# Token-to-partition layout of the input loads and output stores, with an earlier start for batch 0 statistics

A Trainium2 kernel in raw Bass, reviewed for correctness before it was run.

## The reference

~~~python
import numpy as np
import jax
import jax.numpy as jnp
def _softmax(x, axis=-1):
    return jax.nn.softmax(x, axis=axis)
def _gelu(x):
    return jax.nn.gelu(x, approximate=True)
def _silu(x):
    return jax.nn.silu(x)
def _sigmoid(x):
    return jax.nn.sigmoid(x)
def _layernorm(x, axis=-1, eps=1e-05):
    m = jnp.mean(x, axis=axis, keepdims=True)
    v = jnp.var(x, axis=axis, keepdims=True)
    return (x - m) / jnp.sqrt(v + eps)
def _scatter_add(tgt, idx, src, axis=0):
    return tgt.at[idx].add(src)
def _segment_sum(src, seg, n):
    return jax.ops.segment_sum(src, seg, n)
kernel_name = 'mk_prb_d2_jaxref_r8_741ee9'
def setup_inputs(seed: int=0):
    np.random.seed(seed)
    _w = jnp.asarray
    def _L0_attn_setup():
        import jax, jax.numpy as jnp
        import numpy as np
        NUM_HEADS = 16
        def _heads(t, B, N, H, hd):
            return t.reshape(B, N, H, hd).transpose(0, 2, 1, 3)
        key = jax.random.key(seed)
        ks = jax.random.split(key, 9)
        B, N, D = (2, 256, 128)
        w = 0.02
        return {'x': jax.random.normal(ks[0], (B, N, D), dtype=jnp.float32), 'wq': jax.random.normal(ks[1], (D, D), dtype=jnp.float32) * w, 'bq': jax.random.normal(ks[2], (D,), dtype=jnp.float32) * w, 'wk': jax.random.normal(ks[3], (D, D), dtype=jnp.float32) * w, 'bk': jax.random.normal(ks[4], (D,), dtype=jnp.float32) * w, 'wv': jax.random.normal(ks[5], (D, D), dtype=jnp.float32) * w, 'bv': jax.random.normal(ks[6], (D,), dtype=jnp.float32) * w, 'wo': jax.random.normal(ks[7], (D, D), dtype=jnp.float32) * w, 'bo': jax.random.normal(ks[8], (D,), dtype=jnp.float32) * w}
    _L0_attn_in = _L0_attn_setup()
    def _L0_ffn_setup():
        import jax, jax.numpy as jnp
        import numpy as np
        B, T, C, I, E = (4, 256, 128, 352, 7)
        def _swiglu(h, w1, w2, w3):
            return jax.nn.silu(h @ w1.T) * (h @ w3.T) @ w2.T
        key = jax.random.key(seed)
        ks = jax.random.split(key, 9)
        sc_c = 1.0 / np.sqrt(C)
        sc_i = 1.0 / np.sqrt(I)
        return {'x': jax.random.normal(ks[0], (B, T, C), jnp.float32), 'router_w': jax.random.normal(ks[1], (E, C), jnp.float32) * sc_c, 'routing_bias': jnp.zeros((E,), jnp.float32), 'sw1': jax.random.normal(ks[2], (I, C), jnp.float32) * sc_c, 'sw2': jax.random.normal(ks[3], (C, I), jnp.float32) * sc_i, 'sw3': jax.random.normal(ks[4], (I, C), jnp.float32) * sc_c, 'ew1': jax.random.normal(ks[5], (E, I, C), jnp.float32) * sc_c, 'ew2': jax.random.normal(ks[6], (E, C, I), jnp.float32) * sc_i, 'ew3': jax.random.normal(ks[7], (E, I, C), jnp.float32) * sc_c}
    _L0_ffn_in = _L0_ffn_setup()
    def _L1_attn_setup():
        import math
        import jax, jax.numpy as jnp
        import numpy as np
        N_HEADS = 16
        D_EMBED = 128
        key = jax.random.key(seed)
        ks = jax.random.split(key, 5)
        b, l, d = (2, 256, D_EMBED)
        return {'x': jax.random.normal(ks[0], (b, l, d), dtype=jnp.float32), 'w_in': jax.random.normal(ks[1], (3 * d, d), dtype=jnp.float32) * 0.02, 'b_in': jax.random.normal(ks[2], (3 * d,), dtype=jnp.float32) * 0.02, 'w_out': jax.random.normal(ks[3], (d, d), dtype=jnp.float32) * 0.02, 'b_out': jax.random.normal(ks[4], (d,), dtype=jnp.float32) * 0.02}
    _L1_attn_in = _L1_attn_setup()
    def _L1_ffn_setup():
        import jax, jax.numpy as jnp
        import numpy as np
        INPUT_SIZE = 128
        OUTPUT_SIZE = 128
        key = jax.random.key(seed)
        kx, kt, kp, ktn, kpn = jax.random.split(key, 5)
        x = jax.random.normal(kx, (8, 256, INPUT_SIZE), dtype=jnp.float32)
        theta = jax.random.normal(kt, (INPUT_SIZE, OUTPUT_SIZE), dtype=jnp.float32) * 0.02
        phi = jax.random.normal(kp, (INPUT_SIZE, OUTPUT_SIZE), dtype=jnp.float32) * 0.02
        theta_noise = jax.random.normal(ktn, (INPUT_SIZE, OUTPUT_SIZE), dtype=jnp.float32) * 0.01
        phi_noise = jax.random.normal(kpn, (INPUT_SIZE, OUTPUT_SIZE), dtype=jnp.float32) * 0.01
        return {'x': x, 'theta': theta, 'phi': phi, 'theta_noise': theta_noise, 'phi_noise': phi_noise}
    _L1_ffn_in = _L1_ffn_setup()
    _d = {'L0_attn_x': _L0_attn_in['x'], 'L0_attn_wq': _L0_attn_in['wq'], 'L0_attn_bq': _L0_attn_in['bq'], 'L0_attn_wk': _L0_attn_in['wk'], 'L0_attn_bk': _L0_attn_in['bk'], 'L0_attn_wv': _L0_attn_in['wv'], 'L0_attn_bv': _L0_attn_in['bv'], 'L0_attn_wo': _L0_attn_in['wo'], 'L0_attn_bo': _L0_attn_in['bo'], 'L0_ffn_router_w': _L0_ffn_in['router_w'], 'L0_ffn_routing_bias': _L0_ffn_in['routing_bias'], 'L0_ffn_sw1': _L0_ffn_in['sw1'], 'L0_ffn_sw2': _L0_ffn_in['sw2'], 'L0_ffn_sw3': _L0_ffn_in['sw3'], 'L0_ffn_ew1': _L0_ffn_in['ew1'], 'L0_ffn_ew2': _L0_ffn_in['ew2'], 'L0_ffn_ew3': _L0_ffn_in['ew3'], 'L1_attn_w_in': _L1_attn_in['w_in'], 'L1_attn_b_in': _L1_attn_in['b_in'], 'L1_attn_w_out': _L1_attn_in['w_out'], 'L1_attn_b_out': _L1_attn_in['b_out'], 'L1_ffn_theta': _L1_ffn_in['theta'], 'L1_ffn_phi': _L1_ffn_in['phi'], 'L1_ffn_theta_noise': _L1_ffn_in['theta_noise'], 'L1_ffn_phi_noise': _L1_ffn_in['phi_noise']}
    _x0 = _d['L0_attn_x']
    _d['L0_attn_x'] = jax.random.normal(jax.random.fold_in(jax.random.key(seed), 1), (4, 1024, 128), dtype=_x0.dtype)
    del _x0
    return _d
def reference(L0_attn_x, L0_attn_wq, L0_attn_bq, L0_attn_wk, L0_attn_bk, L0_attn_wv, L0_attn_bv, L0_attn_wo, L0_attn_bo, L0_ffn_router_w, L0_ffn_routing_bias, L0_ffn_sw1, L0_ffn_sw2, L0_ffn_sw3, L0_ffn_ew1, L0_ffn_ew2, L0_ffn_ew3, L1_attn_w_in, L1_attn_b_in, L1_attn_w_out, L1_attn_b_out, L1_ffn_theta, L1_ffn_phi, L1_ffn_theta_noise, L1_ffn_phi_noise):
    def _L0_attn_ref(x, wq, bq, wk, bk, wv, bv, wo, bo):
        import jax, jax.numpy as jnp
        import numpy as np
        NUM_HEADS = 16
        def _heads(t, B, N, H, hd):
            return t.reshape(B, N, H, hd).transpose(0, 2, 1, 3)
        B, N, D = x.shape
        H = NUM_HEADS
        hd = D // H
        q = _heads(x @ wq.T + bq, B, N, H, hd)
        k = _heads(x @ wk.T + bk, B, N, H, hd)
        v = _heads(x @ wv.T + bv, B, N, H, hd)
        q2 = jnp.sum(q * q, axis=-1)
        k2 = jnp.sum(k * k, axis=-1)
        qk = jnp.einsum('bhid,bhjd->bhij', q, k)
        d2 = jnp.maximum(q2[..., :, None] + k2[..., None, :] - 2.0 * qk, 1e-12)
        attn = jax.nn.softmax(-jnp.sqrt(d2), axis=-1)
        out = jnp.einsum('bhij,bhjd->bhid', attn, v)
        out = out.transpose(0, 2, 1, 3).reshape(B, N, D)
        return out @ wo.T + bo
    def _L0_ffn_ref(x, router_w, routing_bias, sw1, sw2, sw3, ew1, ew2, ew3):
        import jax, jax.numpy as jnp
        import numpy as np
        B, T, C, I, E = (4, 256, 128, 352, 7)
        def _swiglu(h, w1, w2, w3):
            return jax.nn.silu(h @ w1.T) * (h @ w3.T) @ w2.T
        b, t, c = x.shape
        shared_out = _swiglu(x, sw1, sw2, sw3)
        logits = jnp.clip(x @ router_w.T + routing_bias, -50.0, 50.0)
        probs = jax.nn.sigmoid(logits)
        num_switched = 1
        topk_probs, topk_idx = jax.lax.top_k(probs, num_switched)
        topk_probs = jnp.clip(topk_probs, 1e-08, 1.0 - 1e-08)
        xf = x.reshape(-1, c)
        sel = topk_idx.reshape(-1)
        p = topk_probs.reshape(-1)
        switched = jnp.zeros_like(xf)
        n_experts = ew1.shape[0]
        for e in range(n_experts):
            y = _swiglu(xf, ew1[e], ew2[e], ew3[e])
            w = jnp.where(sel == e, p, 0.0)
            switched = switched + w[:, None] * y
        switched = switched.reshape(b, t, c)
        total_weight = 0.5 + topk_probs.sum(axis=-1)
        total_weight = jnp.clip(total_weight[..., None] + 1e-08, 0.5, 2.0)
        return 0.5 / total_weight * shared_out + switched / total_weight
    def _L1_attn_ref(x, w_in, b_in, w_out, b_out):
        import math
        import jax, jax.numpy as jnp
        import numpy as np
        N_HEADS = 16
        D_EMBED = 128
        b, l, d = x.shape
        h = N_HEADS
        scale = 1.0 / math.sqrt(d // h)
        x_proj = (x @ w_in.T + b_in).reshape(b, l, h, -1)
        q, k, v = jnp.split(x_proj, 3, axis=-1)
        att = jnp.einsum('blhd,bmhd->blmh', q, k) * scale
        att = jax.nn.softmax(att, axis=2)
        opt = jnp.einsum('blmh,blhd->blhd', att, v).reshape(b, l, d)
        return opt @ w_out.T + b_out
    def _L1_ffn_ref(x, theta, phi, theta_noise, phi_noise):
        import jax, jax.numpy as jnp
        import numpy as np
        INPUT_SIZE = 128
        OUTPUT_SIZE = 128
        real = jnp.einsum('bti,io->bto', x, jnp.cos(theta + theta_noise))
        imag = jnp.einsum('bti,io->bto', x, jnp.sin(phi + phi_noise))
        return jnp.sqrt(real * real + imag * imag)
    x = L0_attn_x
    xn = _layernorm(x, axis=-1)
    x = x + _L0_attn_ref(xn, L0_attn_wq, L0_attn_bq, L0_attn_wk, L0_attn_bk, L0_attn_wv, L0_attn_bv, L0_attn_wo, L0_attn_bo) + _L0_ffn_ref(xn, L0_ffn_router_w, L0_ffn_routing_bias, L0_ffn_sw1, L0_ffn_sw2, L0_ffn_sw3, L0_ffn_ew1, L0_ffn_ew2, L0_ffn_ew3)
    xn = _layernorm(x, axis=-1)
    x = x + _L1_attn_ref(xn, L1_attn_w_in, L1_attn_b_in, L1_attn_w_out, L1_attn_b_out) + _L1_ffn_ref(xn, L1_ffn_theta, L1_ffn_phi, L1_ffn_theta_noise, L1_ffn_phi_noise)
    return x
_drawn_inputs = setup_inputs
def setup_inputs(seed=0):
    import zlib
    import numpy as np
    out = dict(_drawn_inputs(seed))
    spreads = {'L0_ffn_routing_bias': (0.0, 0.1)}
    factors = {'L0_attn_wq': 8.0,
     'L0_attn_bq': 8.0,
     'L0_attn_wk': 8.0,
     'L0_attn_bk': 8.0,
     'L0_attn_wv': 8.0,
     'L0_attn_bv': 8.0,
     'L0_attn_wo': 8.0,
     'L0_attn_bo': 2.966,
     'L1_attn_b_in': 8.0,
     'L1_attn_b_out': 3.105,
     'L1_ffn_theta': 8.0,
     'L1_ffn_theta_noise': 8.0}
    for name, (base, spread) in spreads.items():
        noise = np.random.default_rng([zlib.crc32(name.encode()), seed]).standard_normal(out[name].shape)
        drawn = base * np.exp(spread * noise) if base else spread * noise
        out[name] = jnp.asarray(drawn.astype(out[name].dtype))
    for name, factor in factors.items():
        out[name] = (out[name] * factor).astype(out[name].dtype)
    return out
~~~

## The kernel before

This version passed the check below.

Parts that the change does not touch are left out, as marked.

~~~python
from contextlib import ExitStack
import concourse.bass as bass
import numpy as np
from concourse import mybir
F32 = mybir.dt.float32
BF16 = mybir.dt.bfloat16
I32 = mybir.dt.int32
U32 = mybir.dt.uint32
ALU = mybir.AluOpType
ACT = mybir.ActivationFunctionType
AX = mybir.AxisListType.X
P = 128
B, N, D = 4, 1024, 128
H = 16
HD = D // H
NT = N // P
HEADS = B * H
GROUP = 4
GROUPS = HEADS // GROUP
PER_BATCH = H // GROUP
E, I = 7, 352
NE = E + 1
EPS = 1e-5
VW = HD + 1
CH = NT
CHG = GROUP * CH
PAIRS = [(1, 0), (2, 0), (0, 0), (0, 1), (0, 2), (1, 1)]
PART_ROWS = [[slice(0, 3), slice(3, 6, 2), slice(4, 5)], [slice(2, 5), slice(0, 6, 5), slice(1, 2)]]
SUM_ROW = len(PAIRS) * HD
ROWS = SUM_ROW + 6
SIDES = [slice(0, 64), slice(64, 128)]
SCALE1 = float(1.0 / np.sqrt(HD))
LIMITS = [1296.0, 80.0]
GRAM = D + 16.0
JOBS = 7
SHARED = B * NT
PAIRS_OF_JOBS = (JOBS + 1) // 2
FIRST_JOBS, LAST_JOBS = 3, 12
TILES = JOBS * (LAST_JOBS - FIRST_JOBS + 1)
PLACES = TILES - SHARED
assert PLACES >= SHARED + E - 1
CLEARS = [(0, 20), (20, PLACES)]
ROUTED_JOBS = FIRST_JOBS + SHARED // JOBS
LAST_PARTS = [(0, 4), (4, 6), (6, 8)]
def sum_by_act(n, i):
    s = n % H * NT + i
    return n < HEADS - H and 12 <= s < 124 and s % 5 == 1 or n >= HEADS - GROUP and i >= LAST_PARTS[-1][0]
LAST_GROUP = (H - GROUP) * NT
def tile_at(b, s):
    if b < B - 1 or s < LAST_GROUP:
        return b * H + s // NT, s % NT
    s -= LAST_GROUP
    lo, hi = next((lo, hi) for lo, hi in LAST_PARTS if s < GROUP * hi)
    head, i = divmod(s - GROUP * lo, hi - lo)
    return HEADS - GROUP + head, lo + i
FOLDS = [0]
for tile_number in range(HEADS * NT):
    FOLDS.append(FOLDS[-1] + (not sum_by_act(*tile_at(*divmod(tile_number, H * NT)))))
RING = 3
AUX = 3
NEWTON, NEWTON_PLACE = 448, 1
NEWTON_ROUNDS = [7, 8, 9, 10, 11, 12, 13, 15]
NEWTON_BITS = 1597463174.0
PACKS = {
    "early": {"full": {"wq0": D, "wk0": D, "wv0": D, "blk": 64, "rw": E, "bq0": 1, "bk0": 1},
              "rows": {"bv0": D}},
    "fixed": {"full": {"ident": P, "desc": E}, "rows": {"rb": E}},
    "late": {"full": {"wo0": D, "wq1": D, "wk1": D, "wv1": D, "wo1": D, "bq1": 1, "bk1": 1},
             "rows": {"bo0": D, "bv1": D, "bo1": D}},
    "limit": {"full": {"gq1": D, "gk1": D, "heads": D, "hq1": 1, "hk1": 1}},
}
TWO_PI = [6.28125, 0.0019350051879882812, 3.0199159819e-07]
MAGIC = 12582912.0
HALVES = [slice(0, 512), slice(512, 1024)]
# ... lines 75 to 84 left out
class Order:
# ... lines 86 to 112 left out
    def all_free(self, eng):
        for slot, turn in enumerate(self.turn):
            if turn:
                eng.wait_ge(self.free[slot], turn)
def build(nc, d):
    with ExitStack() as ctx, ExitStack() as scores_ctx, ExitStack() as room:
        left = lambda n, s, t=F32: ctx.enter_context(nc.sbuf_tensor(n, s, t))
        right = lambda n, s, t=F32: room.enter_context(nc.sbuf_tensor(n, s, t, side="right"))
        sem = lambda n: nc.alloc_semaphore(name=n)
# ... lines 122 to 144 left out
        scores = lambda n, s, t=F32: scores_ctx.enter_context(nc.sbuf_tensor(n, s, t))
        S = [scores(f"scores{i}", [P, CH * N]) for i in range(GROUP - 1)]
        with ExitStack() as own:
            setup = lambda n, s, t=F32: own.enter_context(nc.sbuf_tensor(n, s, t))
# ... lines 149 to 155 left out
        with ExitStack() as own:
            late_room = lambda n, s, t=F32: own.enter_context(nc.sbuf_tensor(n, s, t))
            EX = [late_room(f"exp{i}", [P, 2, N]) for i in range(NT // 2)]
            X = [None] + [late_room(f"X{b}", [P, NT, D]) for b in range(1, B)]
# ... lines 160 to 162 left out
        early = packed("early", right)
        x0 = [right(f"x0_{i}", [P, NT, D]) for i in range(2)]
        xt0, qf0, kf0 = right("xt0", [P, N]), right("qf0", [P, N]), right("kf0", [P, N])
        qp0, kp0 = right("qp0", [P, 3, N], BF16), right("kp0", [P, 3, N], BF16)
# ... lines 167 to 187 left out
        room.close()
        flat = lambda tile: tile[:, :, :].rearrange("p t c -> p (t c)")
        xn1, xt1, qf1, kf1 = at, att_t, flat(ysh), flat(yro)
        ri = at[:, :, :].rearrange("p (t a) c -> p t a c", a=2)
        psum = lambda c, n, s: c.enter_context(nc.psum_tensor(n, s, F32))
# ... lines 193 to 205 left out
        ring_free = [sem(f"ring_free{i}") for i in range(RING + 1)]
        x_in, x_half = [sem(f"x_in{i}") for i in range(2)], sem("x_half")
        xg_stored = [sem(f"xg_stored{i}") for i in range(2)]
        var_ready, std_ready, xn_ready = (sem(n) for n in ("var_ready", "std_ready", "xn_ready"))
# ... lines 210 to 227 left out
        w_in, w_rest, xj_in, h1_done, gate_done, tanh_done, part_done, hid_done, y_out, y_stored = (
            sem("j_" + n) for n in ("w_in", "w_rest", "xj_in", "h1_done", "gate_done", "tanh_done", "part_done",
                                    "hid_done", "y_out", "y_stored"))
        late_in, X_in, at_in, ysh_in, yro_in = (sem("b_" + n) for n in ("late_in", "X_in", "at_in", "ysh_in", "yro_in"))
        shared_added, routed_added, var1, std1, xn1_ready = (
            sem("b_" + n) for n in ("shared_added", "routed_added", "var", "std", "xn"))
        q_split1, k_split1, q_stored1, k_stored1, v1_out, mixed, mag_half = (
            sem("b_" + n) for n in ("q_split", "k_split", "q_stored", "k_stored", "v", "mixed", "mag_half"))
        zeroed1, exp1_done, summed, inv_done, w_done, weighed = (
            sem("a1_" + n) for n in ("zeroed", "exp", "summed", "inv", "w", "weighed"))
        stk1_in = [sem(f"stk1_in{i}") for i in range(GROUP)]
        mag_root, mag_added, f_added, out_done = (sem("f_" + n) for n in ("mag_root", "mag_added", "added", "out"))
        g_in, g_s, g_copied, g_root, g_max, g_exp, g_turn, g_pt, g_pv, g_rd, g_att, g_out, g_slot = (
            sem("g_" + n) for n in ("in", "s", "copied", "root", "max", "exp", "turn", "pt", "pv", "rd", "att",
                                    "out", "slot"))
        g1_in, g1_s, g1_max, g1_neg, g1_exp, g1_free = (
            sem("g1_" + n) for n in ("in", "s", "max", "neg", "exp", "free"))
        Q, K = 0, 1
        first_order = Order([ring_full, aux_full], ring_free, [*(r[:] for r in ring), aux[:]])
        rows_of = lambda name, lo, n: d[name][lo:lo + n, :].rearrange("(t p) c -> p t c", p=P)
        def load_tokens(sp, o, b):
            if b >= 2:
                sp.wait_ge(xg_stored[b % 2], 16 * (b // 2))
                o.emptied(sp, ("turn0", b - 2))
            sp.dma_start(x0[b % 2][:, :, :], rows_of("x", b * N, N)).then_inc(x_in[b % 2], 16)
        def load_first_tokens(sp):
            for i, done in enumerate((x_in[0], x_half)):
                sp.dma_start(x0[0][:, 4 * i:4 * i + 4, :], rows_of("x", i * 4 * P, 4 * P)).then_inc(done, 16)
        def store_tokens(sp, b):
            sp.wait_ge(xn_ready, NT * (b + 1))
            sp.dma_start(rows_of("xg", b * N, N), x0[b % 2][:, :, :]).then_inc(xg_stored[b % 2], 16)
        def store_stack(sp, layer, side, parts, b, done, lo=0, hi=P):
            dst = d[f"stack{layer}"][b * D + lo:b * D + hi]
            for part in range(3):
                store_part(sp, dst, side, parts, part, done, lo, hi)
        def store_part(sp, dst, side, parts, part, done, lo, hi):
            sp.dma_start(dst[:, PART_ROWS[side][part], side, :], bcast(parts[lo:hi, part, :], 1, 3 - part)
                         ).then_inc(done, 16)
        def store_sums(sp, b, done, lo=0, hi=H):
            sum_rows = d["sums0"][b * H + lo:b * H + hi]
            sp.dma_start(sum_rows[:, 0:3, 0, :], sump[lo:hi, :, :]).then_inc(done, 16)
            sp.dma_start(sum_rows[:, 3:6, 1, :], sump[32 + lo:32 + hi, :, :]).then_inc(done, 16)
        def store_first(sp):
            dst, n = d["stack0"], GROUP * HD
# ... lines 272 to 287 left out
            sp.wait_ge(sum_half, 1)
            store_first_sums(slice(0, 2))
            sp.wait_ge(sump_ready, 1)
            store_first_sums(slice(2, 3))
        def store_prepared_q(sp, b):
            sp.wait_ge(q_split, b + 1)
# ... lines 294 to 308 left out
        def pe_turn0(pe, o, b):
            tile = o.begin(pe, ("turn0", b))
            for t in range(NT):
                pe.wait_ge(xn_ready, NT * b + t + 1)
                mm = nc.tensor.transpose(tile[:, t * P:(t + 1) * P], x0[b % 2][:, t, :], ident)
                if b == 0 and t == 3:
                    mm.then_inc(turn_half, 1)
# ... lines 316 to 334 left out
        def pe_sums0(pe, o, b):
            tile = o.begin(pe, ("sums0", b))
            if b:
                pe.wait_ge(sq_ready, b)
            for i, cols in enumerate(HALVES[::-1]):
                if b == 0:
                    pe.wait_ge(squares, i + 1)
                nc.tensor.matmul(tile[0:32, cols], early["blk"][:, 0:32], sq[:, cols], start=True, stop=True)
            for i, cols in enumerate(HALVES):
                if b == 0:
                    pe.wait_ge(squares, i + 3)
                mm = nc.tensor.matmul(tile[32:64, cols], early["blk"][:, 32:64], sk[:, cols], start=True, stop=True)
            mm.then_inc(ring_full, 1)
        def dve_stats0(dve, chain, b, t):
            if t == 0:
                dve.wait_ge(x_in[b % 2], 16 * (b // 2 + 1))
                if b:
                    dve.wait_ge(xn_ready, NT * b)
            if t == 4 and b == 0:
                dve.wait_ge(x_half, 16)
            st = nc.vector.bn_stats(stats[:, t, :], x0[b % 2][:, t, :])
            if t == NT - 1:
                chain.step(st)
        def dve_variance(dve, chain, ready):
# ... lines 359 to 363 left out
            nc.vector.tensor_scalar(mv[:, :, 1], mv[:, :, 1], EPS, None, ALU.add).then_inc(ready, 1)
        def pool_deviation(pool, n, ready, done):
            pool.wait_ge(ready, n + 1)
            nc.gpsimd.tensor_tensor(rstd[:], mv[:, :, 1], power.to_broadcast([P, NT]), ALU.pow).then_inc(done, 1)
        def normalise0(eng, which, b):
            eng.wait_ge(std_ready, b + 1)
            for t in range(NT):
                which.tensor_scalar(x0[b % 2][:, t, :], x0[b % 2][:, t, :], mv[:, t, 0:1], rstd[:, t:t + 1],
                                    ALU.subtract, ALU.mult).then_inc(xn_ready, 1)
        def dve_keep_turned0(dve, o, b):
# ... lines 374 to 394 left out
        def dve_keep_sums0(dve, o, b):
            tile = o.filled(dve, ("sums0", b))
            dve.wait_ge(sump_ready, b)
            nc.vector.tensor_copy(sums[:], tile[0:64, :]).then_inc(o.release(("sums0", b)), 1)
        def pool_split0(pool, chain, f, parts, done):
            chain.step(nc.gpsimd.tensor_copy(parts[:, 0, :], f))
            chain.wait()
# ... lines 402 to 404 left out
            chain.wait()
            nc.gpsimd.tensor_tensor(parts[:, 2, :], f, parts[:, 1, :], ALU.subtract).then_inc(done, 1)
        def pool_qk0(pool, o, chain, b):
            o.emptied(pool, ("sums0", b - 1))
# ... lines 409 to 461 left out
        def dve_first(dve, o, chain):
# ... lines 463 to 480 left out
            nc.vector.tensor_tensor(sump[:, 2, :], sums[:], sump[:, 1, :], ALU.subtract).then_inc(sump_ready, 1)
        def load_stack0(sp, n, slot, done):
            for side in SIDES:
                load_half_stack0(sp, n, side, slot, done)
        def load_half_stack0(eng, n, side, slot, done):
            load_parts0(eng, n, side, slot, done)
            load_sums0(eng, n, side, slot, done)
        def load_parts0(eng, n, side, slot, done):
            eng.dma_start(stk0[slot][side.start:side.start + SUM_ROW],
                          d["stack0"][n * HD:(n + 1) * HD].rearrange("e r s t -> (e r) s t")).then_inc(done, 16)
        def load_sums0(eng, n, side, slot, done):
            eng.dma_start(stk0[slot][side.start + SUM_ROW:side.start + ROWS], d["sums0"][n]).then_inc(done, 16)
        def load_first_stack(eng, n):
            eng.wait_ge(zeroed, 2)
# ... lines 495 to 581 left out
        def act_root(act, o, group, place):
            o.emptied(act, ("qk", group, place, CH - 1))
            part = S[place][:, 2 * NEWTON if by_newton(group, place) else 0:CH * N]
            nc.scalar.activation(part, part, ACT.Sqrt).then_inc(root_done, 1)
        def act_first_pairs(act, o, place, lo, hi, done):
            for j in range(lo + 1, hi, 2):
                o.emptied(act, ("qk", 0, place, j))
                part = S[place][:, (j - 1) * N:(j + 1) * N]
                root = nc.scalar.activation(part, part, ACT.Sqrt)
            root.then_inc(done, 1)
        def act_first_roots(act, o):
            half = S[0][:, 0:CH // 2 * N]
# ... lines 594 to 620 left out
        TOK = B * NT
        r_room = w2[:, 1:NE, :, :].rearrange("p e k c -> p (e k c)")
        r_end = [0]
        def part(rows, *shape):
            begin, r_end[0] = r_end[0], r_end[0] + int(np.prod(shape))
            assert r_end[0] <= (NE - 1) * 3 * D
# ... lines 627 to 749 left out
        def load_own_tokens(sp):
            sp.dma_start(tokens.rearrange("p (t c) -> p t c", c=D), rows_of("xg", 0, B * N)).then_inc(tok_in, 16)
        def pool_scatter(pool, part):
            if part == 0:
# ... lines 754 to 840 left out
        def dve_keep_hidden(dve, o, v, i):
            tile = o.filled(dve, ("hidden", v, i))
            pair = slice(2 * i, min(2 * i + 2, JOBS))
            nc.vector.tensor_copy(ht[:, pair, :], tile.rearrange("p (j w) -> p j w", w=512)[:, 0:pair.stop - pair.start, 0:3 * P]
                                  ).then_inc(o.release(("hidden", v, i)), 1)
        def dve_keep_down(dve, o, v):
            tile = o.filled(dve, ("down", v))
            dve.wait_ge(y_stored, 16 * (v - FIRST_JOBS))
            nc.vector.tensor_copy(yj[:, :, :], tile[:, 0:JOBS * P].rearrange("p (j c) -> p j c", c=D)
                                  ).then_inc(o.release(("down", v)), 1)
        def pool_store_jobs(pool, o, v):
            o.emptied(pool, ("down", v))
            first = (v - FIRST_JOBS) * JOBS
            pool.dma_start(d["yg"][first * P:(first + JOBS) * P, :].rearrange("(j p) c -> p j c", p=P),
                           yj[:, :, :]).then_inc(y_stored, 16)
        Y_ALL = 16 * (LAST_JOBS - FIRST_JOBS + 1)
        def load_late(sp):
            sp.dma_start(late["full"][:], d["late_full"]).then_inc(late_in, 16)
            sp.dma_start(late["rows"][:], d["late_rows"].to_broadcast([P, 3 * D])).then_inc(late_in, 16)
            sp.dma_start(cs[:], d["cs"]).then_inc(late_in, 16)
        def load_residual(sp, b):
            sp.dma_start(X[b][:, :, :], rows_of("x", b * N, N)).then_inc(X_in, 16)
        def load_attention(sp, b):
            if b:
                sp.wait_ge(mag_half, 2 * b)
            for g in range(PER_BATCH):
                sp.dma_start(at[:, :, g * 32:(g + 1) * 32], d["att0"][b * PER_BATCH + g].rearrange("(t p) c -> p t c", p=P)
                             ).then_inc(at_in, 16)
        def load_shared(sp, b):
            if b:
                sp.wait_ge(q_split1, b)
            sp.dma_start(ysh[:, :, :], rows_of("yg", b * N, N)).then_inc(ysh_in, 16)
        def pool_gather(pool, b):
            if b:
                pool.wait_ge(k_split1, b)
            for t in range(b * NT, (b + 1) * NT):
                pool.indirect_dma_start(
# ... lines 878 to 909 left out
        def dve_add_att(dve, o, b):
            tile = o.filled(dve, ("awo", b))
            dve.wait_ge(X_in, 16 * (b + 1))
            nc.vector.tensor_tensor(X[b][:, :, :], X[b][:, :, :], tile.rearrange("p (t c) -> p t c", c=D), ALU.add
                                    ).then_inc(o.release(("awo", b)), 1)
# ... lines 915 to 1025 left out
        def wait_prepared1(sp, b):
            sp.wait_ge(q_stored1, 48 * (b + 1))
            sp.wait_ge(k_stored1, 48 * (b + 1))
        def load_stack1(sp, n, done):
            sp.dma_start(stk1[n % GROUP][0:SUM_ROW], d["stack1"][n * HD:(n + 1) * HD].rearrange("e r s t -> (e r) s t")
                         ).then_inc(done, 16)
        def scores1(out, place, i):
            for cols in HALVES:
# ... lines 1034 to 1058 left out
        def dve_fold(dve, o, b, s):
            (n, i), k = tile_at(b, s), s % NT
            o.emptied(dve, ("qk1", n, i))
            if not sum_by_act(n, i):
                tile = EX[k // 2]
                nc.vector.scalar_tensor_tensor(
                    out=tile[:, k % 2, 0:N // 2], in0=tile[:, k % 2, 0:N // 2], scalar=1.0,
                    in1=tile[:, k % 2, N // 2:N], op0=ALU.mult, op1=ALU.add,
                    accum_out=den[n // GROUP % 2][:, n % GROUP, i:i + 1]).then_inc(summed, 1)
        def dve_weigh(dve, u, part, number, sums_ready, count):
            side, b, blocks = u % 2, u // PER_BATCH, slice(*part)
            weights, sums_of = wsum[side][:, :, blocks], den[side][:, :, blocks]
            dve.wait_ge(sums_ready, count)
            nc.vector.reciprocal(weights, sums_of).then_inc(inv_done, 1)
            dve.wait_ge(inv_done, number)
            nc.vector.tensor_tensor(weights, weights, sums_of, ALU.mult).then_inc(w_done, 1)
            dve.wait_ge(w_done, number)
            vals = V1[b][:, blocks, u % PER_BATCH * 32:(u % PER_BATCH + 1) * 32].rearrange("p t (h e) -> p t h e", e=HD)
            nc.vector.tensor_tensor(vals, vals, bcast(weights.rearrange("p h t -> p t h"), 3, HD), ALU.mult
                                    ).then_inc(weighed, 1)
        def dve_weigh_last(dve, number):
            lo, hi = LAST_PARTS[number]
            dve_weigh(dve, GROUPS - 1, (lo, hi), GROUPS + number, summed,
                      FOLDS[(B - 1) * H * NT + LAST_GROUP + GROUP * hi])
        def pe_turn_end(pe, o, b, slot):
# ... lines 1084 to 1106 left out
        def dve_add_end(dve, o, b):
            tile = o.filled(dve, ("fwo", b))
            nc.vector.tensor_tensor(X[b][:, :, :], X[b][:, :, :], tile.rearrange("p (t c) -> p t c", c=D),
                                    ALU.add).then_inc(o.release(("fwo", b)), 1)
        def pe_turn_last(pe, o, number, slot):
            lo, hi = LAST_PARTS[number]
            tile = o.begin(pe, ("fturn", B - 1, number), slot)
            pe.wait_ge(weighed, PER_BATCH * B + number)
            for t in range(lo, hi):
                mm = nc.tensor.transpose(tile[:, (t - lo) * P:(t - lo + 1) * P], V1[B - 1][:, t, :], ident)
                if t == hi - 3:
                    yield
            mm.then_inc(o.fills(("fturn", B - 1, number)), 1)
            yield
        def dve_keep_last(dve, o, number):
            lo, hi = LAST_PARTS[number]
            tile = o.filled(dve, ("fturn", B - 1, number))
            nc.vector.tensor_copy(fatt[:, lo * P:hi * P], tile[:, 0:(hi - lo) * P]
                                  ).then_inc(o.release(("fturn", B - 1, number)), 1)
        def pe_project_last(pe, o, number, slot):
            lo, hi = LAST_PARTS[number]
            tile = o.begin(pe, ("fwo", B - 1, number), slot)
            add_bias(tile, "bo1", hi - lo)
            yield
            o.emptied(pe, ("fturn", B - 1, number))
            for t in range(lo, hi):
                mm = nc.tensor.matmul(tile[:, (t - lo) * P:(t - lo + 1) * P], fatt[:, t * P:(t + 1) * P], late["wo1"],
                                      start=False, stop=(t == hi - 1))
                if t < hi - 1:
                    yield
            mm.then_inc(o.fills(("fwo", B - 1, number)), 1)
            yield
        def dve_add_last(dve, o, number):
            lo, hi = LAST_PARTS[number]
            tile = o.filled(dve, ("fwo", B - 1, number))
            tokens_of = X[B - 1][:, lo:hi, :]
            nc.vector.tensor_tensor(tokens_of, tokens_of, tile[:, 0:(hi - lo) * P].rearrange("p (t c) -> p t c", c=D),
                                    ALU.add).then_inc(o.release(("fwo", B - 1, number)), 1)
        def store_last(sp, number):
            lo, hi = ((B - 1) * N + t * P for t in LAST_PARTS[number])
            sp.dma_start(d["out"][lo:hi, :].rearrange("(t p) c -> p t c", p=P),
                         X[B - 1][:, slice(*LAST_PARTS[number]), :]).then_inc(out_done, 16)
        def act_magnitudes(act):
            for b in range(B):
                act.wait_ge(mag_half, 2 * (b + 1))
                nc.scalar.activation(mag[b][:, :, :], mag[b][:, :, :], ACT.Sqrt).then_inc(mag_root, 1)
        def pool_add_magnitudes(pool, o, b, after_end):
            pool.wait_ge(mag_root, b + 1)
            if after_end:
                o.emptied(pool, ("fwo", b))
            else:
                pool.wait_ge(xn1_ready, NT * (b + 1))
            nc.gpsimd.tensor_tensor(X[b][:, :, :], X[b][:, :, :], mag[b][:, :, :], ALU.add).then_inc(mag_added, 1)
        def store_result(sp, b):
            sp.dma_start(d["out"][b * N:(b + 1) * N, :].rearrange("(t p) c -> p t c", p=P), X[b][:, :, :]
                         ).then_inc(out_done, 16)
        def general0(eng, which):
            if which == "dve":
                eng.sem_inc(g_att, 1)
            if which == "pool":
                eng.sem_inc(g_slot, 1)
            with eng.Fori(0, GROUPS) as u:
                with eng.Fori(0, GROUP) as h:
                    n = u * GROUP + h
                    if which == "sp":
                        eng.wait_ge(g_att, NT * n + 1)
                        eng.wait_ge(zeroed, 2)
                        eng.dma_start(stk0[0][0:SUM_ROW], d["stack0"][bass.ds(n * HD, HD)]
                                      .rearrange("e r s t -> (e r) s t")).then_inc(g_in, 16)
                        eng.dma_start(stk0[0][SUM_ROW:ROWS], d["sums0"][bass.ds(n, 1)]
                                      .rearrange("o r s t -> (o r) s t")).then_inc(g_in, 16)
# ... lines 1178 to 1257 left out
        SUMS_AT, EXPERTS_AT = {1: CHG - 1, 2: 8, 3: 8}, 8
        CHOOSE_ROUND, PLACE_ROUND = FIRST_JOBS, FIRST_JOBS + 1
        ATT1_ROUND, ADD1_ROUND, TURN1_ROUND = LAST_JOBS + 1, LAST_JOBS + 2, GROUPS - 1
        LAST_VALUES_AT = [3, 3, 4, 5, 6, 8, 9, 10]
        LAST_OUT_AT, LAST_TURN_AT, LAST_DIVIDE_AT = 10, 14, 13
        FTURN_AT, ATURN_AT, AWO_AT, FWO_AT = 10, 18, 26, 36
# ... lines 1264 to 1266 left out
        WEIGH_LAST_AT = [LAST_GROUP + GROUP * hi for _, hi in LAST_PARTS[:-1]]
        TURN_LAST_AT, KEEP_LAST_AT = [WEIGH_LAST_AT[0] + 4, H * NT - 2], [WEIGH_LAST_AT[0] + 5, H * NT - 4]
        WO_LAST_AT, ADD_LAST_AT = WEIGH_LAST_AT[0] + 8, [H * NT - 6, H * NT - 2]
# ... lines 1270 to 1314 left out
        def _(pe):
            o = first_order
            pe.wait_ge(early_in, 16)
            tile = o.begin(pe, ("gram", 0))
            for i, w in enumerate((early["wq0"], early["wk0"], limit["gq1"], limit["gk1"])):
                if i == 2:
                    pe.wait_ge(limit_in, 16)
# ... lines 1322 to 1371 left out
            def fast(pe):
# ... lines 1373 to 1423 left out
                for b in range(B):
                    for s in range(H * NT):
# ... lines 1426 to 1441 left out
                        if b + 1 < B:
# ... lines 1443 to 1466 left out
                            if V1_AT <= s < V1_AT + 4:
                                next(value)
                            for i, start in enumerate(MIX_AT):
                                if s == start:
                                    mix = pe_mix(pe, o, b + 1, i, AUX)
# ... lines 1472 to 1477 left out
                                if s in (TURN_LAST_AT[i], TURN_LAST_AT[i] + 1 - i):
                                    next(turn_last)
                            if s == WO_LAST_AT:
                                project_last = pe_project_last(pe, o, 0, AUX)
                            if WO_LAST_AT <= s < WO_LAST_AT + 5:
                                next(project_last)
                at_once(pe_project_last(pe, o, 1, None))
                at_once(pe_turn_last(pe, o, 2, None))
                at_once(pe_project_last(pe, o, 2, None))
            general_order, fast_order = o.again(), o.again()
            orders.extend([general_order, fast_order])
            by_guard(pe, general, fast)
        general_order, fast_order = orders
        @block.sync
        def _(sp):
            load_first_tokens(sp)
            sp.dma_start(fixed["full"][:], d["fixed_full"]).then_inc(fixed_in, 16)
            load_tokens(sp, first_order, 1)
            sp.wait_ge(ones_made, 1)
            for side, row in ((0, 0), (1, 3)):
                sp.dma_start(d["sums0"][:, row:row + 3, 1 - side, :],
                             ones_rows[:].rearrange("n (r t) -> n r t", r=3)).then_inc(ones_stored, 16)
            store_first(sp)
            load_first_stack(sp, 0)
            def general(sp):
                o = general_order
                load_first_stack(sp, 1)
                for n in range(2, GROUP):
                    o.filled(sp, ("qk", 0, n - 2, CH - 1))
                    load_stack0(sp, n, n % 2, stk_in[n % 2])
                store_tokens(sp, 0)
# ... lines 1509 to 1544 left out
                for b in range(B):
                    sp.wait_ge(mag_added, b + 1)
                    store_result(sp, b)
                sp.wait_ge(out_done, 16 * B)
            def fast(sp):
                o = fast_order
# ... lines 1551 to 1611 left out
                for n in range(HEADS - GROUP):
# ... lines 1613 to 1621 left out
                        store_prepared_k1(sp, b + 1)
                    o.filled(sp, ("qk1", n, NT - 1))
                    if b == B - 1 and STORE_RESULT_HEAD <= h < STORE_RESULT_HEAD + B - 1:
                        sp.wait_ge(mag_added, h - STORE_RESULT_HEAD + 1)
                        store_result(sp, h - STORE_RESULT_HEAD)
                    if (n + GROUP) % H == 0:
                        wait_prepared1(sp, b + 1)
                    load_stack1(sp, n + GROUP, stk1_in[n % GROUP])
                for i in range(len(LAST_PARTS)):
                    o.emptied(sp, ("fwo", B - 1, i))
                    store_last(sp, i)
                sp.wait_ge(out_done, 16 * (B - 1 + len(LAST_PARTS)))
            by_guard(sp, general, fast)
        @block.scalar
        def _(act):
            act.dma_start(early["full"][:], d["early_full"]).then_inc(early_in, 16)
            act.dma_start(limit["full"][:], d["limit_full"]).then_inc(limit_in, 16)
            for i, (a, b) in enumerate((("theta", "theta_noise"), ("phi", "phi_noise"))):
                act.dma_start(ang[:, i, :], d[a]).then_inc(angles_in, 16)
                act.dma_start(noise[:, i, :], d[b]).then_inc(angles_in, 16)
            act_first(act, first_order)
            def sines(act):
                act.wait_ge(reduced, 1)
                nc.scalar.activation(cs0[:].rearrange("p (a c) -> p a c", a=2), ang[:, :, :], ACT.Sin
                                     ).then_inc(trig_done, 1)
            def general(act):
                sines(act)
                general0(act, "act")
                act_odds(act)
                for v in range(FIRST_JOBS, LAST_JOBS + 1):
                    act_tanh(act, general_order, v)
# ... lines 1653 to 1678 left out
        def _(pool):
            rows = early["rows"]
            pool.dma_start(rows[:], d["early_rows"].to_broadcast([P, rows.shape[1]])).then_inc(rows_in, 16)
            rows = fixed["rows"]
            pool.dma_start(rows[:], d["fixed_rows"].to_broadcast([P, rows.shape[1]])).then_inc(rows_in, 16)
            nc.gpsimd.memset(power, -0.5).then_inc(pool_steps, 1)
            nc.gpsimd.memset(ones_rows[:], 1.0).then_inc(ones_made, 1)
# ... lines 1686 to 1780 left out
                    pool_add_magnitudes(pool, o, b, b < B - 1)
            by_guard(pool, general, fast)
        @block.vector
        def _(dve):
            chain = Chain(dve, dve_steps)
            nc.vector.memset(ones_col, 1.0)
            nc.vector.memset(expert[:], 0)
            nc.vector.memset(zeros, 0.0).then_inc(filled_const, 1)
            for i in range(2):
                nc.vector.memset(pvb[i][:], 0.0)
            nc.vector.memset(vt[:].rearrange("p h t w -> p (h t) w")[:, :, HD], 1.0).then_inc(filled_const, 2)
            def measure0(chain, b):
                for t in range(NT):
                    dve_stats0(dve, chain, b, t)
                dve_variance(dve, chain, var_ready)
            dve.wait_ge(early_in, 16)
            dve.wait_ge(limit_in, 16)
            for i, biases in enumerate((early["full"][:, -2:], limit["full"][:, -2:])):
                size = nc.vector.scalar_tensor_tensor(out=sizes[:, 2 * i:2 * i + 2], in0=biases, scalar=-1.0, in1=biases,
                                                      op0=ALU.mult, op1=ALU.max)
            size.then_inc(held, 1)
            dve.wait_ge(gram_half, 1)
            nc.vector.tensor_scalar(early["wq0"], early["wq0"], -2.0, None, ALU.mult)
            nc.vector.tensor_scalar(bq0s, early["bq0"], -2.0, None, ALU.mult).then_inc(scaled, 1)
            measure0(chain, 0)
            dve.wait_ge(root_first, 1)
            nc.vector.reciprocal(rstd[:], rstd[:]).then_inc(std_ready, 1)
            normalise0(dve, nc.vector, 0)
            tile = first_order.filled(dve, ("gram", 0))
            nc.vector.scalar_tensor_tensor(out=bias_part[:], in0=tile[:, 512:516], scalar=1.0 / 16.0, in1=sizes[:],
                                           op0=ALU.mult, op1=ALU.mult)
            nc.vector.tensor_copy(masked[:], tile[:, 0:4 * P]).then_inc(first_order.release(("gram", 0)), 1)
            first_order.emptied(dve, ("gram", 0))
            chain.step(nc.vector.scalar_tensor_tensor(out=masked[:], in0=masked[:], scalar=-1.0, in1=masked[:],
                                                      op0=ALU.mult, op1=ALU.max))
            chain.wait()
            for i in range(4):
                piece = masked[:, i * P:(i + 1) * P]
                g = nc.vector.scalar_tensor_tensor(out=piece, in0=piece, scalar=1.0, in1=limit["heads"],
                                                   op0=ALU.mult, op1=ALU.mult, accum_out=row_sums[:, i:i + 1])
# ... lines 1821 to 1824 left out
            for layer in range(2):
                cols = slice(2 * layer, 2 * layer + 2)
                fits = nc.vector.tensor_scalar(within[:, cols], row_sums[:, cols], GRAM, LIMITS[layer], ALU.mult,
                                               ALU.is_le)
            fits.then_inc(held, 1)
            measure0(chain, 1)
            dve_first_q(dve, first_order)
            tile = first_order.filled(dve, ("count", 0))
# ... lines 1833 to 1844 left out
            dve_keep_turned0(dve, fast_order, 1)
            done = chain.count
            def project0(o, b):
                if b > 1:
# ... lines 1849 to 1872 left out
            def general(dve):
                o, chain = general_order, Chain(dve, dve_steps, done)
                for b in range(1, B):
                    if b > 1:
                        measure0(chain, b)
                    project0(o, b)
                    dve_keep_sums0(dve, o, b)
# ... lines 1880 to 1904 left out
            def fast(dve):
                o, chain = fast_order, Chain(dve, dve_steps, done)
                for r in range(GROUPS):
                    for s in range(CHG) if r else ():
# ... lines 1909 to 1918 left out
                    if r == 0:
                        measure0(chain, 2)
                    if r < B - 1:
                        project0(o, r + 1)
                        if r == 1:
                            measure0(chain, 3)
                        if r == B - 2:
                            dve_clip(dve, o)
# ... lines 1927 to 2003 left out
def kernel(L0_attn_x, L0_attn_wq, L0_attn_bq, L0_attn_wk, L0_attn_bk, L0_attn_wv, L0_attn_bv,
# ... lines 2005 to 2051 left out
    d = {n: nc.dram_tensor(f"in_{n}", a.shape, F32, kind="ExternalInput").ap() for n, a in arrays.items()}
    for layer in "01":
        d["stack" + layer] = nc.dram_tensor("stack" + layer, (HEADS * HD, len(PAIRS), 2, N), BF16,
                                            kind="Internal").ap()
    d["sums0"] = nc.dram_tensor("sum_rows0", (HEADS, 6, 2, N), BF16, kind="Internal").ap()
    for n in ("xg", "yg"):
        d[n] = nc.dram_tensor(n, (TILES * P, D), F32, kind="Internal").ap()
    d["cs"] = nc.dram_tensor("cs_rows", (P, 2 * D), F32, kind="Internal").ap()
    d["v0"] = nc.dram_tensor("v0", (HEADS, P, NT * VW), F32, kind="Internal").ap()
    d["att0"] = nc.dram_tensor("att0", (GROUPS, N, GROUP * HD), F32, kind="Internal").ap()
    d["out"] = nc.dram_tensor("out", (B * N, D), F32, kind="ExternalOutput").ap()
# ... lines 2063 to 2066 left out
~~~

## The change

Each partition should take eight consecutive tokens, so that a batch moves between DRAM and SBUF in runs of 4 KiB per partition instead of rows of 512 bytes. The same `tokens_of` view serves the loads of `x`, the residual loads and the stores of `out`, while the scratch tensors keep their own order. The two halves of batch 0 are issued from SP and ACT side by side, and the vector engine measures batch 0 before it waits for the weights.

~~~diff
--- before.py
+++ after.py
@@ -244,16 +244,17 @@
             sem("g1_" + n) for n in ("in", "s", "max", "neg", "exp", "free"))
         Q, K = 0, 1
         first_order = Order([ring_full, aux_full], ring_free, [*(r[:] for r in ring), aux[:]])
         rows_of = lambda name, lo, n: d[name][lo:lo + n, :].rearrange("(t p) c -> p t c", p=P)
+        tokens_of = lambda name, b: d[name][b * N:(b + 1) * N, :].rearrange("(p t) c -> p t c", t=NT)
         def load_tokens(sp, o, b):
             if b >= 2:
                 sp.wait_ge(xg_stored[b % 2], 16 * (b // 2))
                 o.emptied(sp, ("turn0", b - 2))
-            sp.dma_start(x0[b % 2][:, :, :], rows_of("x", b * N, N)).then_inc(x_in[b % 2], 16)
-        def load_first_tokens(sp):
-            for i, done in enumerate((x_in[0], x_half)):
-                sp.dma_start(x0[0][:, 4 * i:4 * i + 4, :], rows_of("x", i * 4 * P, 4 * P)).then_inc(done, 16)
+            sp.dma_start(x0[b % 2][:, :, :], tokens_of("x", b)).then_inc(x_in[b % 2], 16)
+        def load_first_tokens(eng, i):
+            eng.dma_start(x0[0][:, 4 * i:4 * i + 4, :], tokens_of("x", 0)[:, 4 * i:4 * i + 4, :]
+                          ).then_inc((x_in[0], x_half)[i], 16)
         def store_tokens(sp, b):
             sp.wait_ge(xn_ready, NT * (b + 1))
             sp.dma_start(rows_of("xg", b * N, N), x0[b % 2][:, :, :]).then_inc(xg_stored[b % 2], 16)
         def store_stack(sp, layer, side, parts, b, done, lo=0, hi=P):
@@ -858,9 +859,9 @@
             sp.dma_start(late["full"][:], d["late_full"]).then_inc(late_in, 16)
             sp.dma_start(late["rows"][:], d["late_rows"].to_broadcast([P, 3 * D])).then_inc(late_in, 16)
             sp.dma_start(cs[:], d["cs"]).then_inc(late_in, 16)
         def load_residual(sp, b):
-            sp.dma_start(X[b][:, :, :], rows_of("x", b * N, N)).then_inc(X_in, 16)
+            sp.dma_start(X[b][:, :, :], tokens_of("x", b)).then_inc(X_in, 16)
         def load_attention(sp, b):
             if b:
                 sp.wait_ge(mag_half, 2 * b)
             for g in range(PER_BATCH):
@@ -1138,15 +1139,14 @@
             yield
         def dve_add_last(dve, o, number):
             lo, hi = LAST_PARTS[number]
             tile = o.filled(dve, ("fwo", B - 1, number))
-            tokens_of = X[B - 1][:, lo:hi, :]
-            nc.vector.tensor_tensor(tokens_of, tokens_of, tile[:, 0:(hi - lo) * P].rearrange("p (t c) -> p t c", c=D),
+            rows = X[B - 1][:, lo:hi, :]
+            nc.vector.tensor_tensor(rows, rows, tile[:, 0:(hi - lo) * P].rearrange("p (t c) -> p t c", c=D),
                                     ALU.add).then_inc(o.release(("fwo", B - 1, number)), 1)
         def store_last(sp, number):
-            lo, hi = ((B - 1) * N + t * P for t in LAST_PARTS[number])
-            sp.dma_start(d["out"][lo:hi, :].rearrange("(t p) c -> p t c", p=P),
-                         X[B - 1][:, slice(*LAST_PARTS[number]), :]).then_inc(out_done, 16)
+            part_of = slice(*LAST_PARTS[number])
+            sp.dma_start(tokens_of("out", B - 1)[:, part_of, :], X[B - 1][:, part_of, :]).then_inc(out_done, 16)
         def act_magnitudes(act):
             for b in range(B):
                 act.wait_ge(mag_half, 2 * (b + 1))
                 nc.scalar.activation(mag[b][:, :, :], mag[b][:, :, :], ACT.Sqrt).then_inc(mag_root, 1)
@@ -1157,10 +1157,9 @@
             else:
                 pool.wait_ge(xn1_ready, NT * (b + 1))
             nc.gpsimd.tensor_tensor(X[b][:, :, :], X[b][:, :, :], mag[b][:, :, :], ALU.add).then_inc(mag_added, 1)
         def store_result(sp, b):
-            sp.dma_start(d["out"][b * N:(b + 1) * N, :].rearrange("(t p) c -> p t c", p=P), X[b][:, :, :]
-                         ).then_inc(out_done, 16)
+            sp.dma_start(tokens_of("out", b), X[b][:, :, :]).then_inc(out_done, 16)
         def general0(eng, which):
             if which == "dve":
                 eng.sem_inc(g_att, 1)
             if which == "pool":
@@ -1489,9 +1488,9 @@
             by_guard(pe, general, fast)
         general_order, fast_order = orders
         @block.sync
         def _(sp):
-            load_first_tokens(sp)
+            load_first_tokens(sp, 0)
             sp.dma_start(fixed["full"][:], d["fixed_full"]).then_inc(fixed_in, 16)
             load_tokens(sp, first_order, 1)
             sp.wait_ge(ones_made, 1)
             for side, row in ((0, 0), (1, 3)):
@@ -1633,8 +1632,9 @@
                 sp.wait_ge(out_done, 16 * (B - 1 + len(LAST_PARTS)))
             by_guard(sp, general, fast)
         @block.scalar
         def _(act):
+            load_first_tokens(act, 1)
             act.dma_start(early["full"][:], d["early_full"]).then_inc(early_in, 16)
             act.dma_start(limit["full"][:], d["limit_full"]).then_inc(limit_in, 16)
             for i, (a, b) in enumerate((("theta", "theta_noise"), ("phi", "phi_noise"))):
                 act.dma_start(ang[:, i, :], d[a]).then_inc(angles_in, 16)
@@ -1792,8 +1792,9 @@
             def measure0(chain, b):
                 for t in range(NT):
                     dve_stats0(dve, chain, b, t)
                 dve_variance(dve, chain, var_ready)
+            measure0(chain, 0)
             dve.wait_ge(early_in, 16)
             dve.wait_ge(limit_in, 16)
             for i, biases in enumerate((early["full"][:, -2:], limit["full"][:, -2:])):
                 size = nc.vector.scalar_tensor_tensor(out=sizes[:, 2 * i:2 * i + 2], in0=biases, scalar=-1.0, in1=biases,
@@ -1801,9 +1802,8 @@
             size.then_inc(held, 1)
             dve.wait_ge(gram_half, 1)
             nc.vector.tensor_scalar(early["wq0"], early["wq0"], -2.0, None, ALU.mult)
             nc.vector.tensor_scalar(bq0s, early["bq0"], -2.0, None, ALU.mult).then_inc(scaled, 1)
-            measure0(chain, 0)
             dve.wait_ge(root_first, 1)
             nc.vector.reciprocal(rstd[:], rstd[:]).then_inc(std_ready, 1)
             normalise0(dve, nc.vector, 0)
             tile = first_order.filled(dve, ("gram", 0))
~~~

## The check

The check is the build for the chip, then a run in the instruction-level simulator with its race detector on. The run must end, and the outputs must be finite and agree with the reference within bounds. The ways it can end:

A. it passes
B. a data race: two accesses to the same memory (SBUF, PSUM or DRAM) that nothing orders, a PSUM bank conflict among them
C. a semaphore race: a wait that different increments can meet, or an increment or clear that is not ordered with a wait and can change what the wait sees
D. deadlock or hang: instructions wait on each other for ever, whether the build finds the cycle, the simulator stops, or the run times out
E. NaN or inf turns up in an output or on the way
F. wrong values: finite, but they differ from the reference by more than the check allows
G. a read of memory that was never written or still holds another tile's data, or an access out of bounds
H. the build refuses the kernel: no space, an operand or instruction that the hardware rules do not allow, or a check of the builder such as low-precision accumulation
I. the chip stops the program with an error

## The review, before the run

**Token order (most to lose).** `tokens_of` is `"(p t) c -> p t c"` with `t=NT`, so slot (p, t) now holds token 8p + t instead of 128t + p. This is correct only if every entry and exit uses the same permutation and nothing between them depends on true position.

- Entries: `load_tokens`, `load_first_tokens` and `load_residual` all use `tokens_of("x", …)`. Exits: `store_result` and `store_last` both use `tokens_of("out", …)`. No visible `rows_of("x"` or raw `d["out"]` access remains after the change.
- `xg` is still stored through `rows_of("xg", …)`, so row 128t + p of `xg` holds slot (p, t). `load_own_tokens`, `load_shared` and `load_attention` read with the same `(t p)` view and land in the same slot. Scratch tensors only ever see the internal order.
- Attention 0 has no mask or position term, and queries, keys and values share one order. The diagonal stays i = j.
- Routing decides per token. Order changes only which place a token takes, and `PLACES >= SHARED + E - 1` covers any order.
- Attention 1 sums weights over m and multiplies by the token's own v, so it commutes with the permutation. The last FFN works per token.
- Only the summation order over keys changes, which is rounding.

**`store_last` in DRAM.** The three parts used to be separate row ranges. They now interleave: part 0 writes rows 8p..8p+3, part 1 rows 8p+4..8p+5, part 2 rows 8p+6..8p+7. They are disjoint element by element, but their bounding ranges overlap and no wait separates them. A detector that compared only extents would report this. The passing version already does the same in `store_part`: `PART_ROWS` includes `slice(3, 6, 2)` and `slice(4, 5)`, interleaved within one stack and unordered. The pattern is accepted.

**First load on two queues.** SP writes `x0[0][:, 0:4]` and increments `x_in[0]` by 16. ACT writes `x0[0][:, 4:8]` and increments `x_half` by 16. The ranges are disjoint. `dve_stats0` waits `x_in[0] >= 16` at t = 0 and `x_half >= 16` at t = 4. No visible wait relied on both loads sharing SP's queue. The next increment of `x_in[0]` is the batch 2 load, behind `xg_stored` and `turn0`, hence behind `xn_ready` and the statistics. No wait can be met by the wrong increment, and the reload cannot overtake ACT's half.

**`measure0(chain, 0)` moved up.** No `chain.step` lies between the old and new places, so step counts, `done` and `var_ready` keep their values. DVE now blocks on two unconditional DMAs before it increments `held` and `scaled`. Neither DMA waits on anything, and each is the first of its queue, so no cycle forms. `var_ready` only arrives earlier for ACT's root.

**Ordering the old place might have lent.** `sizes` is written before `held` and read later for `bias_part`. The chain waits inside `measure0` used to lie between them. Now `normalise0` lies between: its `eng.wait_ge(std_ready, b + 1)` waits on the reciprocal issued after `sizes`, on the same in-order engine, so the write has finished. The scaled `wq0` and `bq0s` are covered by `scaled` and the same wait. `mv[:, t, 0:1]` is written earlier than before and read behind the same wait.

**Shapes and names.** 1024 rows over t = 8 gives p = 128, matching `[P, NT, D]`. The slice `[:, 4*i:4*i+4, :]` has a pitch of 1024 elements and 512 contiguous ones, with the same counts on both sides. `b` is a Python integer at every visible call. The local `tokens_of` in `dve_add_last` became `rows`, and `out_done` still totals 16 × (B − 1 + 3).

**Least trusted place.** The interleaved `store_last`, together with the chance that unseen code touches `x` or `out` in the old order.

A 93%, B 2%, C 0.5%, D 0.5%, E 0.5%, F 2.5%, G 0.5%, H 0.5%, I 0%.

Forecast: A

## The result

The version passed the check. It also gave the right result on a Trainium2 chip.

## Which parts matter

Each of these was run through the same check:

- the change without its part at lines 1142 to 1148 (from `tokens_of = X[B - 1][:, lo:hi, :]`) of the kernel before: gave wrong values ("output 0 (4, 1024, 128): relative error 6.596e-01 (under 2e-2 is asked for); farthest at (3, 1007, 2): -5.08036470413208 for 2.957761287689209")

## Why

The new layout holds because every shown load of `x` and every shown store of `out` was moved to it together. `tokens_of` is `"(p t) c -> p t c"` with `t=NT`, so slot (p, t) carries token 8p + t, where the old view gave 128t + p. The loads in `load_tokens`, `load_first_tokens` and `load_residual` use it, and so do the stores in `store_result` and `store_last`.

The run with the part at lines 1142 to 1148 left out decides this point for `store_last`. There `store_last` kept the old `"(t p) c -> p t c"` rows for batch B − 1 = 3 while `X[B - 1]` held tokens in the new order. The values were wrong, with a relative error of 6.596e-01, farthest at (3, 1007, 2). Row 1007 is 128·7 + 111, so it was written from slot (111, 7), which now holds token 8·111 + 7 = 895. The two views agree only where 7p = 127t, which is two of the 1024 rows of the batch. That part also holds the rename in `dve_add_last`, but there the old `tokens_of` is a local name used only inside that function, so the wrong values come from the store.

Between entry and exit, nothing shown depends on the order beyond rounding. `xg` is written and read back through `rows_of`, and `load_shared` and `load_attention` use the same `(t p)` form on scratch tensors, so a slot returns to the same slot. Attention has no mask or position term, and the FFNs work per token. A scratch tensor stored with one view and loaded with the other would give the same kind of wrong values as the left-out part (not run).

The three stores of `store_last` now interleave in `out`: rows 8p to 8p+3, then 8p+4 and 8p+5, then 8p+6 and 8p+7. They are disjoint by element though their extents overlap, and the race detector accepted them. Each still follows `o.emptied(sp, ("fwo", B - 1, i))`. The final wait is unchanged: three whole batches and three parts, 16 × 6 = 96.

The first load is split over SP and ACT. The halves write `x0[0][:, 0:4]` and `x0[0][:, 4:8]`, and each has its own semaphore through `(x_in[0], x_half)[i]`. `dve_stats0` waits for the first at t = 0 and the second at t = 4. One shared semaphore with a wait for 16 would have been unsafe, since the Trainium skill, "DMA: Bandwidth & Descriptors", states that increments of two transfers in flight can together meet such a wait (not run).

`measure0(chain, 0)` moved ahead of the waits for the weights. The lines it passes contain no `chain.step`, so chain counts stay the same. The two loads it needs are first on their queues and wait for nothing, so `held` and `scaled` are delayed but not blocked. `bias_part` still reads `sizes` after `normalise0`, whose wait on `std_ready` follows an instruction issued later on the same engine.

The evidence does not separate the other parts: no run shows the load changes, the split over ACT or the moved `measure0` on their own. Nothing shown gives a time, so any gain in speed is not settled.

## On a chip

This version also gave the right result on a Trainium2 chip, so the interleaved stores and the load split over two queues held there in that run. A simulator pass alone leaves open how DMAs from SP and ACT really overlap. The Trainium skill, "DMA: Bandwidth & Descriptors", says that both run on the same engines and that completion need not be in issue order, and here only the separate semaphores and waits in the code cover that.

## The review in hindsight

The forecast was right. The deciding step was the list of entries and exits, with the statement that the layout "is correct only if every entry and exit uses the same permutation and nothing between them depends on true position". The run without the `store_last` part confirms the first half of that statement: one exit left in the old order spoils the last batch.

The review also met the most alarming-looking place with evidence from the passing version. It pointed to `PART_ROWS` with `slice(3, 6, 2)` and `slice(4, 5)` as interleaved, unordered writes that the race detector had already accepted, and the new stores were accepted too.

The split load and the moved statistics were closed with wait values and the absence of a `chain.step`, and nothing in the result contradicts that. The review named `store_last` as least trusted mainly for its overlapping extents. The left-out run shows that the same function also carried the risk of wrong values, which the review covered under token order.

## What to carry to other kernels

When a change alters how tokens map to partitions, list every load and store that crosses the boundary, including special paths for the last batch, and check that all use one view. One store left in the old order gave finite but wrong values. Work out a few slots with numbers, and check that scratch tensors are written and read with the same view and that no step in between depends on a token's true position. Where one load becomes two in flight, give each its own semaphore, as the skill page on DMA advises.
